# A change to a kernel

A Trainium2 kernel in raw Bass. Each change is traced through the code before it is run; then its result is given, and at the end why.

## The inputs

From the reference program:

~~~python
kernel_name = 'mk_decoder_preln_d4_seqx_r8_040d6f'
~~~

The reference program's inputs, by name, type and shape:

~~~text
x: float32 [8, 128, 128]
ctx_1024: float32 [8, 128, 128]
mask_BxS2_bf1: bool [8, 128]
L0_attn_ln_w: float32 [128]
L0_attn_ln_b: float32 [128]
L0_attn_W_in: float32 [128, 512]
L0_attn_conv_w: float32 [256, 1, 4]
L0_attn_conv_b: float32 [256]
L0_attn_W_xproj: float32 [256, 136]
L0_attn_W_dt: float32 [8, 256]
L0_attn_b_dt: float32 [256]
L0_attn_A_log: float32 [256, 64]
L0_attn_D: float32 [256]
L0_attn_W_out: float32 [256, 128]
L0_xattn_W_q: float32 [128, 128]
L0_xattn_W_kv: float32 [128, 256]
L0_xattn_W_c: float32 [128, 128]
L0_ffn_gate_weight: float32 [8, 128]
L0_ffn_w_gate: float32 [8, 64, 128]
L0_ffn_w_up: float32 [8, 64, 128]
L0_ffn_w_down: float32 [8, 128, 64]
L0_ffn_ws_gate: float32 [128, 128]
L0_ffn_ws_up: float32 [128, 128]
L0_ffn_ws_down: float32 [128, 128]
L1_attn_qkv_w: float32 [384, 128]
L1_attn_qkv_b: float32 [384]
L1_attn_proj_w: float32 [128, 128]
L1_attn_proj_b: float32 [128]
L1_attn_rel_pos_emb: float32 [255, 128]
L1_xattn_W: float32 [128, 256]
L1_xattn_b: float32 [128]
L1_ffn_Wg: float32 [128, 16]
L1_ffn_bg: float32 [16]
L1_ffn_bias: float32 [16]
L1_ffn_W1: float32 [16, 128, 256]
L1_ffn_b1: float32 [16, 256]
L1_ffn_W2: float32 [16, 256, 128]
L1_ffn_b2: float32 [16, 128]
L2_attn_wq: float32 [128, 128]
L2_attn_wk: float32 [128, 32]
L2_attn_wv: float32 [128, 32]
L2_attn_wo: float32 [128, 128]
L2_xattn_w_sim: float32 [384]
L2_xattn_b_sim: float32 [1]
L2_xattn_W_qv: float32 [512, 128]
L2_xattn_b_qv: float32 [128]
L2_ffn_ln1_w: float32 [128]
L2_ffn_ln1_b: float32 [128]
L2_ffn_ln2_w: float32 [128]
L2_ffn_ln2_b: float32 [128]
L2_ffn_Wqkv: float32 [128, 384]
L2_ffn_bqkv: float32 [384]
L2_ffn_Wo: float32 [128, 128]
L2_ffn_bo: float32 [128]
L2_ffn_gate_W: float32 [128, 8]
L2_ffn_fc1_w: float32 [8, 512, 128]
L2_ffn_fc1_b: float32 [8, 512]
L2_ffn_fc2_w: float32 [8, 128, 512]
L2_ffn_fc2_b: float32 [8, 128]
L3_attn_W_attn: float32 [128, 256]
L3_attn_b_attn: float32 [256]
L3_attn_W_k2: float32 [128, 128]
L3_attn_b_k2: float32 [128]
L3_attn_W_proj: float32 [128, 128]
L3_attn_b_proj: float32 [128]
L3_xattn_Wq: float32 [128, 128]
L3_xattn_bq: float32 [128]
L3_xattn_Wk: float32 [128, 128]
L3_xattn_bk: float32 [128]
L3_xattn_Wv: float32 [128, 128]
L3_xattn_bv: float32 [128]
L3_xattn_Wo: float32 [128, 128]
L3_xattn_bo: float32 [128]
L3_ffn_shared_up: float32 [512, 128]
L3_ffn_shared_gate: float32 [512, 128]
L3_ffn_shared_down: float32 [128, 512]
L3_ffn_routed_up: float32 [7, 512, 128]
L3_ffn_routed_gate: float32 [7, 512, 128]
L3_ffn_routed_down: float32 [7, 128, 512]
L3_ffn_router_w: float32 [7, 128]
~~~

## The kernel

This version passes the check below. Parts that the changes do not touch are left out, as marked.

~~~python
from contextlib import ExitStack
import numpy as np
import concourse.bass as bass
from concourse import mybir
F32 = mybir.dt.float32
BF16 = mybir.dt.bfloat16
U8 = mybir.dt.uint8
U32 = mybir.dt.uint32
ACT = mybir.ActivationFunctionType
ALU = mybir.AluOpType
AX = mybir.AxisListType
B, S, D = 8, 128, 128
T = B * S
HALF = 512
H, DH = 16, 8
HG = 4
NG = H // HG
# ... lines 18 to 20 left out
INNER, STATE, RANK, TAPS = 256, 64, 8, 4
IC = INNER // 128
FREQ = S // 2 + 1
class Steps:
    def __init__(self, sem):
        self.sem, self.n, self.i, self.k = sem, 0, None, 0
    def inc(self, instruction):
        instruction.then_inc(self.sem, 1)
        if self.i is None:
            self.n += 1
            return self.n
        self.k += 1
        return self.i * self.per + (self.n + self.k)
    def done(self, engine, instruction):
        engine.wait_ge(self.sem, self.inc(instruction))
# ... lines 36 to 42 left out
    def __init__(self, sem, depth, spare=0):
        self.sem, self.depth, self.spare = sem, depth, spare
        self.start = depth + spare
# ... lines 46 to 50 left out
    table, at = {}, 0
# ... lines 52 to 79 left out
ROWS_AT, ROWS_N = layout(ROWS)
# ... lines 81 to 84 left out
        def sb(name, shape, dt=F32):
            return ctx.enter_context(nc.sbuf_tensor(name, shape, dt))
        def sem(name):
            return ctx.enter_context(nc.semaphore(name))
        self.X = sb("X", [S, B, D])
        self.XN = sb("XN", [S, B, D])
        self.XNT = sb("XNT", [D, T])
# ... lines 92 to 110 left out
        self.pe_steps, self.act_steps = Steps(sem("pe_steps")), Steps(sem("act_steps"))
        self.dve_steps, self.pool_steps = Steps(sem("dve_steps")), Steps(sem("pool_steps"))
# ... lines 113 to 122 left out
        self.proj, self.evac = sem("proj"), sem("evac")
        self.n_proj = self.n_evac = self.n_values = 0
# ... lines 125 to 137 left out
        self.sem = sem
    def w(self, name, rows=slice(0, 128)):
        for table, pack in ((MAMBA_AT, self.mamba_pack), (SMALL_AT, self.small_pack)):
            if name in table:
                at, n = table[name]
                return pack[rows, at:at + n]
        raise KeyError(name)
    def row(self, name):
        at, n = ROWS_AT[name]
# ... lines 147 to 165 left out
        def _(pool):
            for ring in m.rings["pool"]:
                pool.sem_inc(ring.sem, ring.start)
            nc.gpsimd.memset(m.neghalf[:], -0.5)
        @block.tensor
        def _(pe):
            for ring in m.rings["tensor"]:
                pe.sem_inc(ring.sem, ring.start)
        @block.scalar
        def _(act):
            for ring in m.rings["scalar"]:
                act.sem_inc(ring.sem, ring.start)
# ... lines 178 to 183 left out
            nc.vector.tensor_copy(m.identb[:], m.w("ident"))
            nc.vector.tensor_tensor(m.select2[:], m.w("ident")[:, 0:STATE], m.w("ident")[:, STATE:], ALU.add)
def norm_stage(nc, m, src, dst, weight=None, bias=None):
    with ExitStack() as ctx:
        norm = Norm(nc, m, ctx, src, dst, weight, bias)
        norm.emit(ctx.enter_context(nc.Block()))
class Norm:
    def __init__(self, nc, m, ctx, src, dst, weight=None, bias=None):
        n = m.n_norm
        m.n_norm += 1
        self.nc, self.m, self.n, self.src, self.dst, self.weight, self.bias = nc, m, n, src, dst, weight, bias
        self.stats = ctx.enter_context(nc.sbuf_tensor(f"stats{n}", [S, B, 6], F32))
        self.mv = ctx.enter_context(nc.sbuf_tensor(f"mv{n}", [S, B, 2], F32))
        self.ve = ctx.enter_context(nc.sbuf_tensor(f"ve{n}", [S, B], F32))
        self.rstd = ctx.enter_context(nc.sbuf_tensor(f"rstd{n}", [S, B], F32))
        self.ps = ctx.enter_context(nc.psum_tensor(f"norm_ps{n}", [D, T], F32))
    def emit(self, block, ready=(None, None)):
        nc, m, n, src, dst, ps = self.nc, self.m, self.n, self.src, self.dst, self.ps
        stats, mv, ve, rstd, weight, bias = self.stats, self.mv, self.ve, self.rstd, self.weight, self.bias
        HB = B // 2
# ... lines 204 to 236 left out
        def _(pool):
            for half in range(2):
                bs = slice(half * HB, (half + 1) * HB)
                pool.wait_ge(m.stats_ready, 2 * n + half + 1)
                nc.gpsimd.tensor_tensor(rstd[:, bs], ve[:, bs], m.neghalf[:, bs], ALU.pow).then_inc(m.rstd_ready, 1)
        @block.tensor
        def _(pe):
            for b in range(B):
                pe.wait_ge(m.normed, n * B + b + 1)
                t = nc.tensor.transpose(ps[:, b * S:(b + 1) * S], dst[:, b, :], m.w("ident"))
                if b % 4 == 3:
                    t.then_inc(m.turned, 1)
        @block.scalar
        def _(act):
            act.wait_ge(m.turned, 2 * n + 2)
            copy_turned(nc.scalar, 1)
def project(nc, m, jobs):
    with ExitStack() as ctx:
        ps = [ctx.enter_context(nc.psum_tensor(f"proj_ps{m.n_proj}_{i}", [128, HALF], F32)) for i in range(4)]
        block = ctx.enter_context(nc.Block())
# ... lines 257 to 260 left out
        cols = lambda half: slice(half * HALF, (half + 1) * HALF)
# ... lines 262 to 290 left out
        ps = [[ctx.enter_context(nc.psum_tensor(f"in_ps{call}_{i}_{k}", [128, HALF], F32))
               for k in range(2 if turn else 1)] for i in range(slots)]
# ... lines 293 to 296 left out
        block = ctx.enter_context(nc.Block())
# ... lines 298 to 301 left out
        cols = lambda half: slice(half * HALF, (half + 1) * HALF)
# ... lines 303 to 363 left out
def attend(nc, m, QT, KT, V, O, bias=None, token_masks=None):
# ... lines 365 to 367 left out
    scale = float(DH) ** -0.5
    with ExitStack() as ctx:
        sb = lambda name, shape, dt=F32: ctx.enter_context(nc.sbuf_tensor(f"{name}_a{call}", shape, dt))
# ... lines 371 to 379 left out
        block = ctx.enter_context(nc.Block())
        ident = m.w("ident")
# ... lines 382 to 390 left out
        def _(pool):
            with pool.Fori(0, B // 2) as i:
                for lane in range(2):
                    pool.wait_ge(m.scored.sem, i * SC + (U0 + NG * lane + NG))
                    at = bass.ds(i * (2 * S) + lane * S, S)
# ... lines 396 to 402 left out
        def _(pe):
            def score(i, u):
# ... lines 405 to 410 left out
                if token_masks is not None:
                    qm, km = token_masks
                    at = bass.ds(i * (2 * S) + u // NG * S, S)
# ... lines 414 to 480 left out
        def _(act):
            def exp(i, u):
                n = i * SC + (U0 + u)
                act.wait_ge(m.shifted.sem, m.shifted.ended(n))
                nc.scalar.activation(shifted[u % 4][:], shifted[u % 4][:], ACT.Exp,
                                     scale=scale).then_inc(m.exped.sem, 1)
# ... lines 487 to 499 left out
def out_project(nc, m, O, weight, bias_row=None, bias_times=1.0, target=None, norm=None):
    Y = m.X if target is None else target
    n = m.n_tail
    m.n_tail += 1
    with ExitStack() as ctx:
        OT = ctx.enter_context(nc.sbuf_tensor(f"OT{n}", [D, T], F32))
        ps = ctx.enter_context(nc.psum_tensor(f"tail_t{n}", [D, T], F32))
        py = ctx.enter_context(nc.psum_tensor(f"tail_y{n}", [S, B, D], F32))
        norm = Norm(nc, m, ctx, *(norm or (m.X, m.XN)))
        block = ctx.enter_context(nc.Block())
        ready = []
# ... lines 511 to 513 left out
        halves = [slice(0, HALF), slice(HALF, T)]
        @block.tensor
        def _(pe):
            for b in range(B):
                t = nc.tensor.transpose(ps[:, b * S:(b + 1) * S], O[:, b, :], m.w("ident"))
                if b % 4 == 3:
                    t.then_inc(m.proj, 1)
            for b in range(B):
# ... lines 522 to 524 left out
                if b % 4 == 3:
                    t.then_inc(m.proj, 1)
        @block.scalar
        def _(act):
            for half in range(2):
                act.wait_ge(m.proj, base_p + half + 1)
                nc.scalar.activation(OT[:, halves[half]], ps[:, halves[half]], ACT.Copy).then_inc(m.evac, 1)
        @block.vector
        def _(dve):
            if bias_row is not None:
                m.dve_steps.done(dve, nc.vector.scalar_tensor_tensor(
                    out=Y[:], in0=bcast_mid(bias_row, B), scalar=bias_times, in1=Y[:], op0=ALU.mult, op1=ALU.add))
            for half in range(2):
                dve.wait_ge(m.proj, base_p + 3 + half)
                bs = slice(4 * half, 4 * half + 4)
                ready.append((m.dve_steps.sem, m.dve_steps.inc(
# ... lines 541 to 552 stand in the diff
                                                             "table_stored"))
        widened, cleared = m.sem("mask_widened"), m.sem("masks_cleared")
        tab = m.dram["rel_table"]
        @block.sync
        def _(sp):
            sp.wait_ge(copied, 1)
            sp.dma_start(tab, tableT[:]).then_inc(stored, 16)
            sp.wait_ge(stored, 16)
            sp.dma_start(m.pos_bias[:], bass.AP(tab.tensor, tab.offset, [[1, S], [2 * S, H], [1, S]])
                         ).then_inc(m.bias_loaded, 16)
        @block.vector
        def _(dve):
# ... lines 565 to 569 left out
            nc.vector.tensor_reduce(table[:], m.rel[:].rearrange("p c (h d) -> p c h d", h=H), AX.X,
                                    ALU.add).then_inc(summed, 1)
        @block.tensor
        def _(pe):
            pe.wait_ge(summed, 1)
# ... lines 575 to 584 stand in the diff
            act.wait_ge(widened, 1)
            nc.scalar.activation(m.q_mask[0:1, :], mask[0:1, :], ACT.Copy)
            nc.scalar.activation(m.k_mask[0:1, :], mask[0:1, :], ACT.Copy, scale=BIG)
        @block.gpsimd
        def _(pool):
            pool.wait_ge(widened, 1)
# ... lines 591 to 605 stand in the diff
        def _(pe):
            for b in range(B):
                for k, (source, w) in enumerate(terms):
                    t = nc.tensor.matmul(py[:, b, :], source(b), w, start=(k == 0), stop=(k == len(terms) - 1))
                if b % 4 == 3:
                    t.then_inc(m.proj, 1)
        @block.vector
        def _(dve):
# ... lines 614 to 617 left out
            for half in range(2):
                dve.wait_ge(m.proj, base + half + 1)
                bs = slice(4 * half, 4 * half + 4)
                ready.append((m.dve_steps.sem, m.dve_steps.inc(
# ... lines 622 to 624 left out
def mamba_stage(nc, m):
    norm_stage(nc, m, m.X, m.XN)
    norm_stage(nc, m, m.XN, m.O, m.w("ln_w"), m.w("ln_b"))
    with ExitStack() as outer:
        sb = lambda name, shape, dt=F32: outer.enter_context(nc.sbuf_tensor(name, shape, dt))
        u = sb("u", [128, IC, T])
        gate = sb("gate", [128, IC, T])
        delta = sb("delta", [128, IC, T])
        du = sb("du", [128, IC, T])
# ... lines 634 to 757 stand in the diff
    h = [[sb(f"h{c}{p}", [128, T]) for p in range(2)] for c in range(IC)]
    hC = [[sb(f"hC{c}{p}", [128, T]) for p in range(2)] for c in range(IC)]
    Cs = [sb(f"Cs{p}", [128, T]) for p in range(2)]
# ... lines 761 to 767 stand in the diff
    fed, scanned, weighed = Ring(m.sem("fed"), 4), Ring(m.sem("scanned"), 4), Ring(m.sem("c_weighed"), 4)
    first_summed, others_summed, summed1 = m.sem("first_summed"), m.sem("others_summed"), m.sem("summed1")
    halves = [slice(0, HALF), slice(HALF, T)]
    with nc.Block() as block:
        @block.gpsimd
        def _(pool):
            for ring in (weighed,):
                pool.sem_inc(ring.sem, ring.start)
            for c in range(IC):
# ... lines 777 to 783 stand in the diff
                pe.sem_inc(ring.sem, ring.start)
        @block.scalar
        def _(act):
            for ring in (c_copied, decayed):
                act.sem_inc(ring.sem, ring.start)
        @block.vector
        def _(dve):
            for ring in (fed, scanned):
                dve.sem_inc(ring.sem, ring.start)
            dve.sem_inc(first_summed, 1)
    with nc.Block() as block:
        @block.tensor
        def _(pe):
            def spread(out, n, c):
                for half in range(2):
                    for part, row in ((m.select2[:, bass.ds(n, 1)], BC[c]),
                                      (m.identb[:, bass.ds(n + c * STATE, 1)], BC[2])):
# ... lines 801 to 813 stand in the diff
                    if k != 2:
                        pe.wait_ge(weighed.sem, i * (2 * PASS) + (2 * k + 1))
                        add(0, p).then_inc(others_summed, 1)
                    pe.wait_ge(fed.sem, i * (2 * PASS) + (2 * k + 4))
                    spread(Bp, n, 0).then_inc(spread_b.sem, 1)
                    pe.wait_ge(c_copied.sem, n + 2)
                    spread(Cp, n, 1).then_inc(spread_c.sem, 1)
                    pe.wait_ge(weighed.sem, i * (2 * PASS) + (2 * k + 2))
                    add(1, p).then_inc(summed1, 1)
# ... lines 823 to 830 stand in the diff
                for k in range(PASS):
                    n, p = i * PASS + k, k % 2
                    for c in range(IC):
                        use = i * (2 * PASS) + (2 * k + c)
                        act.wait_ge(scanned.sem, scanned.free(use))
                        nc.scalar.activation(
                            decay[c][p][:, :, 1:S], delta[:, c, :].rearrange("p (b s) -> p b s", b=B)[:, :, 1:S],
                            ACT.Exp, scale=A[:, c, bass.ds(n, 1)]).then_inc(decayed.sem, 1)
                        if c == 0:
                            act.wait_ge(spread_c.sem, spread_c.ended(n))
                            act.wait_ge(weighed.sem, i * (2 * PASS) + (2 * k + 2))
                            nc.scalar.activation(Cs[p][:], Cp[:], ACT.Copy).then_inc(c_copied.sem, 1)
        @block.vector
        def _(dve):
            with dve.Fori(0, STATE // PASS) as i:
                for k in range(PASS):
                    n, p = i * PASS + k, k % 2
                    dve.wait_ge(spread_b.sem, spread_b.ended(n))
                    for c in range(IC):
                        use = i * (2 * PASS) + (2 * k + c)
                        dve.wait_ge(scanned.sem, scanned.ended(use) - 2)
                        nc.vector.tensor_tensor(inp[c][:], du[:, c, :], Bp[:], ALU.mult).then_inc(fed.sem, 1)
                    for c in range(IC):
                        use = i * (2 * PASS) + (2 * k + c)
# ... lines 855 to 858 left out
                            h[c][p][:], decay[c][p][:].rearrange("p b s -> p (b s)"), inp[c][:], 0.0,
                            ALU.mult, ALU.add).then_inc(scanned.sem, 1)
                    if k == 1:
# ... lines 862 to 871 stand in the diff
                for k in range(PASS):
                    n, p = i * PASS + k, k % 2
                    pool.wait_ge(c_copied.sem, c_copied.ended(n))
                    for c in range(IC):
                        use = i * (2 * PASS) + (2 * k + c)
                        pool.wait_ge(scanned.sem, scanned.ended(use))
                        if c == 1:
                            pool.wait_ge(summed1, n + 1)
                        elif k == 2:
                            pool.wait_ge(first_summed, i + 2)
                        else:
                            pool.wait_ge(others_summed, i * (PASS - 1) + (k + 1 - k // 2))
                        nc.gpsimd.tensor_tensor(hC[c][p][:], h[c][p][:], Cs[p][:], ALU.mult).then_inc(weighed.sem, 1)
    ps_ctx.close()
class Route:
    def __init__(self, nc, m, ctx, E, weight, kind, comb, rows=()):
        self.nc, self.m, self.E, self.weight, self.kind, self.comb, self.rows = nc, m, E, weight, kind, comb, rows
# ... lines 889 to 891 left out
        sb = lambda name, shape, dt=F32: ctx.enter_context(nc.sbuf_tensor(f"{name}_r{n}", shape, dt))
# ... lines 893 to 895 left out
        self.ps = ctx.enter_context(nc.psum_tensor(f"logits{n}", [S, B, EP], F32))
    def emit(self, block):
        nc, m, n, E, EP, kind, comb = self.nc, self.m, self.n, self.E, self.EP, self.kind, self.comb
        val, eq, best, index, indexf = self.val, self.eq, self.best, self.index, self.indexf
        wt, tmp, ps = self.wt, self.tmp, self.ps
# ... lines 901 to 955 left out
        def _(pe):
            for b in range(B):
                t = nc.tensor.matmul(ps[:, b, 0:E], m.XNT[:, b * S:(b + 1) * S], self.weight, start=True, stop=True)
            t.then_inc(m.logits_done, 1)
# ... lines 960 to 971 left out
def expert_stage(nc, m, layer, routed, FC, kind, func, weights, rows=(), b2=None, gated=False, last=False):
    E = 8 if gated else routed
    EP = 16 if E > 8 else 8
# ... lines 975 to 980 left out
    F = FC * 128
    down = 2 * F if gated else F
    with ExitStack() as ctx:
        sb = lambda name, shape, dt=F32: ctx.enter_context(nc.sbuf_tensor(f"{name}_e{call}", shape, dt))
        comb = sb("comb", [S, B, EP])
        route = Route(nc, m, ctx, routed, m.w(f"{layer}_router"), kind, comb[:], rows)
        W = [sb(f"W{i}", [128, down + F + (0 if gated else FC)]) for i in range(2)]
        hid = [sb(f"hid{i}", [128, FC, HALF]) for i in range(2)]
        silu = [sb(f"silu{i}", [128, HALF]) for i in range(2)]
        G = [ctx.enter_context(nc.psum_tensor(f"G{call}_{i}", [128, HALF], F32)) for i in range(2)]
        U = [ctx.enter_context(nc.psum_tensor(f"U{call}_{i}", [128, HALF], F32)) for i in range(2)] if gated else G
        Y = [ctx.enter_context(nc.psum_tensor(f"Y{call}_{i}", [S, B // 2, D], F32)) for i in range(2)]
        norm = None if last else Norm(nc, m, ctx, m.X, m.XN)
        block = ctx.enter_context(nc.Block())
# ... lines 995 to 998 left out
        def _(sp):
            with sp.Fori(0, E // 2) as i:
                for e in range(2):
                    sp.wait_ge(m.y_done.sem, i * 4 + m.y_done.ended(S0 + 2 * e - 3))
                    sp.dma_start(W[e][:], weights[bass.ds(i * 2 + e, 1)].squeeze(0)).then_inc(m.w_loaded[e], 16)
        @block.tensor
        def _(pe):
            with pe.Fori(0, E // 2) as i:
                def up(s):
# ... lines 1008 to 1010 left out
                    for fc in range(FC):
                        u = unit(i, s, fc)
                        pe.wait_ge(m.act_done.sem, m.act_done.free(u + U0))
                        at = slice(fc * 128, (fc + 1) * 128)
                        cols = slice(half * HALF, (half + 1) * HALF)
                        t = nc.tensor.matmul(G[fc % 2][:], W[e][:, at], m.XNT[:, cols], start=True, stop=True)
                        if gated:
                            pe.wait_ge(m.h_done.sem, m.h_done.free(u + H0))
                            at = slice(F + fc * 128, F + (fc + 1) * 128)
# ... lines 1020 to 1079 left out
        done = m.added.ended(8 * (E0 + E) - 1)
        ready = ((m.added.sem, done - 4), (m.added.sem, done))
# ... lines 1082 to 1091 left out
                    t = nc.tensor.transpose(norm.ps[0:EP, b * S:(b + 1) * S], comb[:, b, :], m.w("ident"))
# ... lines 1093 to 1103 left out
            def _(act):
                for half in range(2):
                    act.wait_ge(m.comb_turned, k + half + 1)
                    cols = slice(half * HALF, (half + 1) * HALF)
                    nc.scalar.activation(combT[:, cols], norm.ps[0:EP, cols], ACT.Copy).then_inc(m.comb_copied, 1)
# ... lines 1109 to 1122 left out
    cols = lambda half: slice(half * HALF, (half + 1) * HALF)
    with ExitStack() as ctx:
        sb = lambda name, shape, dt=F32: ctx.enter_context(nc.sbuf_tensor(f"{name}_f0", shape, dt))
# ... lines 1126 to 1128 left out
        at = lambda c: slice(c * 128, (c + 1) * 128)
# ... lines 1130 to 1164 left out
            def _(act):
                for u, (c, half) in enumerate(units):
                    act.wait_ge(m.proj, base_p + u + 1)
                    nc.scalar.activation(hid[:, c, cols(half)], G[u % 2][:], ACT.Silu)
                    nc.scalar.activation(up[:, c, cols(half)], U[u % 2][:], ACT.Copy).then_inc(m.evac, 1)
            @block.gpsimd
            def _(pool):
                for u, (c, half) in enumerate(units):
                    pool.wait_ge(m.evac, base_e + u + 1)
                    x = hid[:, c, cols(half)]
                    nc.gpsimd.tensor_tensor(x, x, up[:, c, cols(half)], ALU.mult).then_inc(hid_ready, 1)
# ... lines 1176 to 1186 left out
        add_products(nc, m, [((lambda b, c=c: hid[:, c, b * S:(b + 1) * S]), wd[:, at(c)]) for c in range(C)])
def cross_attention0(nc, m):
    with ExitStack() as ctx:
        sb = lambda name, shape, dt=F32: ctx.enter_context(nc.sbuf_tensor(f"{name}_x0", shape, dt))
# ... lines 1191 to 1199 left out
        sb = lambda name, shape, dt=F32: ctx.enter_context(nc.sbuf_tensor(f"{name}_a1", shape, dt))
# ... lines 1201 to 1203 left out
        bias = sb("bias", [S, H, S])
        ps_ctx = ExitStack()
        ps = [ps_ctx.enter_context(nc.psum_tensor(f"bias_ps{g}", [S, HALF], F32)) for g in range(NG)]
        base = m.n_proj
# ... lines 1208 to 1210 left out
            def _(dve):
                dve.wait_ge(m.bias_loaded, 16)
                nc.vector.scalar_tensor_tensor(out=m.pos_bias[:], in0=m.pos_bias[:], scalar=float(DH) ** 0.5,
                                               in1=bcast_mid(m.w("causal_flip"), H), op0=ALU.mult,
                                               op1=ALU.add).then_inc(m.bias_scaled, 1)
            @block.tensor
            def _(pe):
                pe.wait_ge(m.bias_scaled, 1)
                for g in range(NG):
                    nc.tensor.matmul(ps[g][:], m.w("flip"), m.pos_bias[:, g * BN:(g + 1) * BN, :], start=True,
                                     stop=True).then_inc(m.proj, 1)
            @block.scalar
            def _(act):
                for g in range(NG):
                    act.wait_ge(m.proj, base + g + 1)
                    nc.scalar.activation(bias[:, g * BN:(g + 1) * BN, :], ps[g][:].rearrange("p (h k) -> p h k", h=BN),
                                         ACT.Copy)
# ... lines 1228 to 1230 left out
        attend(nc, m, QT, KT, V, m.O, bias=lambda g: bias[:, g * HG:(g + 1) * HG, :])
# ... lines 1232 to 1237 left out
            def _(dve):
                m.dve_steps.done(dve, nc.vector.tensor_reduce(
                    mean[:], m.CT[:].rearrange("p (b s) -> p b s", b=B), AX.X, ALU.add))
                nc.vector.tensor_scalar(mean[:], mean[:], 1.0 / S, None, ALU.mult)
# ... lines 1242 to 1249 left out
        sb = lambda name, shape, dt=F32: ctx.enter_context(nc.sbuf_tensor(f"{name}_a2", shape, dt))
# ... lines 1251 to 1255 left out
        attend(nc, m, QT, KT, V, m.O, bias=m.causal)
# ... lines 1257 to 1259 left out
        sb = lambda name, shape, dt=F32: outer.enter_context(nc.sbuf_tensor(f"{name}_x2", shape, dt))
# ... lines 1261 to 1265 left out
        steps = m.dve_steps
        halves = [slice(0, HALF), slice(HALF, T)]
# ... lines 1268 to 1306 left out
                    nc.tensor.transpose(small[0:B, 128:256], best[:], m.w("ident")).then_inc(m.proj, 2)
                @block.scalar
                def _(act):
                    act.wait_ge(steps.sem, v["shift"])
                    nc.scalar.activation(P[:], P[:], ACT.Exp).then_inc(m.evac, 1)
                    act.wait_ge(steps.sem, v["bshift"])
                    nc.scalar.activation(batt[:], batt[:], ACT.Exp).then_inc(m.evac, 1)
# ... lines 1314 to 1323 left out
                    nc.tensor.transpose(small[:, 0:B], batt[:], m.w("ident", slice(0, B))[:, 0:B]).then_inc(m.proj, 1)
                    for b in range(B):
                        t = nc.tensor.transpose(pt[:, b * S:(b + 1) * S], P[:, b, :], m.w("ident"))
# ... lines 1327 to 1361 left out
        add_products(nc, m, [((lambda b, f=f: f[:, b * S:(b + 1) * S]), w[:, k * D:(k + 1) * D])
                             for k, f in enumerate((m.XNT, F2, F3, F4))], bias_row=m.row("L2x_b"))
# ... lines 1364 to 1366 left out
        sb = lambda name, shape, dt=F32: ctx.enter_context(nc.sbuf_tensor(f"{name}_b2", shape, dt))
# ... lines 1368 to 1371 left out
        attend(nc, m, QT, KT, V, m.O, bias=m.causal)
# ... lines 1373 to 1376 left out
        def _(dve):
            nc.vector.tensor_tensor(m.X[:], m.X[:], m.XN[:], ALU.add)
# ... lines 1379 to 1382 left out
        sb = lambda name, shape, dt=F32: ctx.enter_context(nc.sbuf_tensor(f"{name}_a3", shape, dt))
# ... lines 1384 to 1387 left out
        attend(nc, m, QT, KT, V, m.O, bias=m.causal)
# ... lines 1389 to 1394 left out
                def _(pe):
                    for b in range(B):
                        t = nc.tensor.transpose(later[0:S - 1, b, :], m.XNT[:, b * S + 1:(b + 1) * S], m.w("ident"))
                    t.then_inc(m.proj, 1)
                @block.vector
                def _(dve):
                    dve.wait_ge(m.proj, base + 1)
                    v4 = lambda a: a.rearrange("p b (h d) -> p b h d", h=H)
                    for b in range(B):
                        heads = lambda a: a[0:S - 1, b, :].rearrange("p (h d) -> p h d", h=H)
                        nc.vector.tensor_tensor(V[0:S - 1, b, :, 0:DH], heads(later), heads(m.O), ALU.subtract)
# ... lines 1406 to 1408 left out
            def _(dve):
                nc.vector.scalar_tensor_tensor(out=m.O[:], in0=O2[:], scalar=m.w("row1"), in1=m.O[:], op0=ALU.mult,
                                               op1=ALU.add)
# ... lines 1412 to 1493 left out
            def _(act):
                act.wait_ge(steps.sem, v["shift"])
                nc.scalar.activation(wt[:], wt[:], ACT.Exp).then_inc(m.evac, 2)
# ... lines 1497 to 1508 left out
        def _(pe):
            for b in range(B):
                t = nc.tensor.matmul(ps[:, b, :], source[:, b * S:(b + 1) * S], weight, start=True, stop=True)
                if b % 4 == 3:
                    t.then_inc(m.proj, 1)
        @block.vector
        def _(dve):
            for half in range(2):
                dve.wait_ge(m.proj, base + half + 1)
                bs = slice(4 * half, 4 * half + 4)
                nc.vector.tensor_tensor(out[:, bs, :], ps[:, bs, :], bcast_mid(bias_row, B // 2), ALU.add)
# ... lines 1520 to 1530 left out
            def _(sp):
                if stages < 3:
                    sp.wait_ge(m.bias_loaded, 16)
                sp.dma_start(dram["out"], m.X[:]).then_inc(m.stored, 16)
                sp.wait_ge(m.stored, 16)
# ... lines 1536 to 1639 left out
def kernel(**inputs):
# ... lines 1641 to 1654 left out
    dram = {name: nc.dram_tensor(name, list(v.shape), mybir.dt.from_np(v.dtype), kind="ExternalInput").ap()
            for name, v in arrays.items()}
    dram["rel_table"] = nc.dram_tensor("rel_table", [H, 2 * S], F32, kind="Internal").ap()
# ... lines 1658 to 1661 left out
~~~

## The check

Each version is built for the chip and then run in the instruction-level simulator with its race detector on. The run must end, and the outputs must be finite and agree with the reference within bounds. A version can fail by a data race, a semaphore race, a deadlock, NaN or inf, wrong values, a read of memory that it has not written, or a refusal by the build. The simulator fills memory that was never written with NaN and refuses most reads of bytes that still belong to an earlier tile. The race detector takes semaphore waits and drains, with what follows from them, as order. Queue order serves between TensorE's matmuls and transposes, except in the row-tile case below; on another engine it does not order a compute instruction's write after an earlier compute instruction's read, whatever the distance. It also counts as data races, when nothing orders them, two engines on one PSUM bank and 32-partition quadrant, reads included; two matmuls from different row tiles of one tiling mode into one bank and quadrant; and two Pool instructions in which different Q7 cores both read or both write the same 16 partitions, the cores being counted from each operand's start partition. A wait on an engine's compute instruction covers its earlier compute instructions. Most reads of SBUF or PSUM bytes last written under another tensor's name are refused, padding included.

## Change 1, to the kernel above

~~~diff
--- before.py
+++ after.py
@@ -541,12 +541,11 @@
                     nc.vector.tensor_tensor(Y[:, bs, :], Y[:, bs, :], py[:, bs, :], ALU.add))))
         norm.emit(block, ready)
 class EarlyWork:
-    def __init__(self, nc, m, ctx):
-        self.nc, self.m = nc, m
+    def __init__(self, nc, m, ctx, ps):
+        self.nc, self.m, self.ps = nc, m, ps[0:H, 0:2 * S]
         self.table = ctx.enter_context(nc.sbuf_tensor("table", [128, 2, H], F32))
         self.tableT = ctx.enter_context(nc.sbuf_tensor("tableT", [H, 2 * S], F32))
         self.mask = m.O[:].rearrange("p b d -> p (b d)")
-        self.ps = ctx.enter_context(nc.psum_tensor("table_ps", [H, 2 * S], F32))
     def emit(self, block):
         nc, m, table, tableT, mask, ps = self.nc, self.m, self.table, self.tableT, self.mask, self.ps
         summed, turned, copied, stored = (m.sem(n) for n in ("table_summed", "table_turned", "table_copied",
@@ -575,10 +574,11 @@
             for c in range(2):
                 t = nc.tensor.transpose(ps[:, c * 128:(c + 1) * 128], table[:, c, :], m.w("ident"))
             t.then_inc(turned, 1)
+            pe.wait_ge(copied, 1)
         @block.scalar
         def _(act):
             act.wait_ge(turned, 1)
-            nc.scalar.activation(tableT[:], ps[:], ACT.Copy).then_inc(copied, 1)
+            nc.scalar.activation(tableT[:], ps, ACT.Copy).then_inc(copied, 1)
             act.wait_ge(m.loaded_rest, 96)
             nc.scalar.activation(mask, m.mask8[:], ACT.Copy).then_inc(widened, 1)
             act.wait_ge(cleared, 1)
@@ -591,15 +591,12 @@
             view = mask.rearrange("p (b s) -> p b s", b=B)
             for out, name in ((m.masked_cos, "rope0c"), (m.masked_sin, "rope0s")):
                 nc.gpsimd.tensor_tensor(out[:], view, bcast_mid(m.w(name), B), ALU.mult)
-def add_products(nc, m, terms, extra=None, bias_row=None, norm=True, early=False):
+def add_products(nc, m, terms, extra=None, bias_row=None, norm=True):
     with ExitStack() as ctx:
         py = ctx.enter_context(nc.psum_tensor(f"sum_y{m.n_proj}", [S, B, D], F32))
         norm = Norm(nc, m, ctx, m.X, m.XN) if norm else None
-        early = EarlyWork(nc, m, ctx) if early else None
         block = ctx.enter_context(nc.Block())
         ready = []
-        if early is not None:
-            early.emit(block)
         base = m.n_proj
         m.n_proj += 2
         @block.tensor
@@ -634,124 +631,198 @@
         A = sb("A", [128, IC, STATE])
         BC = [sb(f"BC{i}", [2 * STATE, T], BF16) for i in range(3)]
         y = sb("y", [128, IC, T])
-        with ExitStack() as ctx:
-            pre = lambda name, shape, dt=F32: ctx.enter_context(nc.sbuf_tensor(name, shape, dt))
-            padded = [pre(f"padded{c}", [128, B, S + TAPS - 1]) for c in range(IC)]
-            conv = pre("conv", [128, IC, T])
-            BCf = pre("BCf", [2 * STATE, T])
-            dt_low = pre("dt_low", [RANK, T])
-            conv_w = m.w("conv_w").rearrange("p (c k) -> p c k", c=IC)
-            with nc.Block() as block:
-                @block.gpsimd
-                def _(pool):
+        mamba_inputs(nc, m, u, gate, delta, du, A, BC, y)
+        Y = [outer.enter_context(nc.psum_tensor(f"Y{c}", [128, T], F32)) for c in range(IC)]
+        scan_block(nc, m, outer, delta, du, A, BC, y, Y)
+        mamba_output(nc, m, gate, y, Y)
+def mamba_inputs(nc, m, u, gate, delta, du, A, BC, y):
+    with ExitStack() as ctx:
+        sb = lambda name, shape, dt=F32: ctx.enter_context(nc.sbuf_tensor(name, shape, dt))
+        ps = lambda name, rows=128: ctx.enter_context(nc.psum_tensor(name, [rows, HALF], F32))
+        padded = [sb(f"padded{c}", [128, B, S + TAPS - 1]) for c in range(IC)]
+        conv = sb("conv", [128, IC, T])
+        BCf, dt_low = sb("BCf", [2 * STATE, T]), sb("dt_low", [RANK, T])
+        low, e, w, ln_w = (sb(name, [128, IC, T]) for name in ("low", "e", "w", "ln_w_"))
+        rest, mid = sb("rest", [2 * STATE, T]), sb("mid", [2 * STATE, T], BF16)
+        Xp, Gp, Dp = ([ps(f"{name}{c}") for c in range(IC)] for name in ("Xp", "Gp", "Dp"))
+        BCp, DTp = ps("BCp"), ps("DTp", RANK)
+        (pads_ready, x_done, x_copied, g_done, g_copied, conv_done, u_ready, dt_done, dt_copied, bc_done, bc_copied,
+         delta_done, delta_copied, low_ready, e_ready, w_ready, ln_ready, delta_ready, high_ready, rest_ready,
+         mid_ready) = (m.sem(f"mamba_{n}") for n in (
+             "pads_ready", "x_done", "x_copied", "g_done", "g_copied", "conv_done", "u_ready", "dt_done", "dt_copied",
+             "bc_done", "bc_copied", "delta_done", "delta_copied", "low_ready", "e_ready", "w_ready", "ln_ready",
+             "delta_ready", "high_ready", "rest_ready", "mid_ready"))
+        is_b, is_c = slice(0, STATE), slice(STATE, 2 * STATE)
+        conv_w = m.w("conv_w").rearrange("p (c k) -> p c k", c=IC)
+        W_in, W_dt = m.w("W_in"), m.w("W_dt", slice(0, RANK))
+        W_x = m.w("W_xproj").rearrange("p (c n) -> p c n", c=IC)
+        cols = [slice(0, HALF), slice(HALF, T)]
+        HB = B // 2
+        halves = range(2)
+        block = ctx.enter_context(nc.Block())
+        @block.tensor
+        def _(pe):
+            for ps, at, done, copied in ((Xp, 0, x_done, x_copied), (Gp, INNER, g_done, g_copied)):
+                for h in halves:
                     for c in range(IC):
-                        nc.gpsimd.memset(padded[c][:, :, 0:TAPS - 1], 0.0)
-            W_in = m.w("W_in")
-            jobs = [((lambda half, c=c: padded[c][:, 4 * half:4 * half + 4, TAPS - 1:]),
-                     [W_in[:, c * 128:(c + 1) * 128]], [m.XNT[:]], None) for c in range(IC)]
-            jobs += [(gate[:, c, :], [W_in[:, INNER + c * 128:INNER + (c + 1) * 128]], [m.XNT[:]], None, ACT.Silu)
-                     for c in range(IC)]
-            project(nc, m, jobs)
-            with nc.Block() as block:
-                @block.vector
-                def _(dve):
-                    for k in range(TAPS):
-                        for c in range(IC):
-                            out = conv[:, c, :].rearrange("p (b s) -> p b s", b=B)
-                            tap = padded[c][:, :, k:k + S]
-                            if k == 0:
-                                t = nc.vector.tensor_scalar(out, tap, conv_w[:, c, 0:1], m.w("conv_b")[:, c:c + 1],
-                                                            ALU.mult, ALU.add)
-                            else:
-                                t = nc.vector.scalar_tensor_tensor(out=out, in0=tap, scalar=conv_w[:, c, k:k + 1],
-                                                                   in1=out, op0=ALU.mult, op1=ALU.add)
-                            v = m.dve_steps.inc(t)
-                        dve.wait_ge(m.dve_steps.sem, v)
-                v_conv = m.dve_steps.n
-                @block.scalar
-                def _(act):
-                    act.wait_ge(m.dve_steps.sem, v_conv)
-                    nc.scalar.activation(u[:], conv[:], ACT.Silu)
-            W_x = m.w("W_xproj").rearrange("p (c n) -> p c n", c=IC)
-            project(nc, m, [(dt_low[:], [W_x[:, c, 0:RANK] for c in range(IC)], [u[:, c, :] for c in range(IC)], None),
-                            (BCf[:], [W_x[:, c, RANK:] for c in range(IC)], [u[:, c, :] for c in range(IC)], None)])
-            W_dt = m.w("W_dt", slice(0, RANK))
-            project(nc, m, [(delta[:, c, :], [W_dt[:, c * 128:(c + 1) * 128]], [dt_low[:]], m.w("b_dt")[:, c:c + 1])
-                            for c in range(IC)])
-            softplus_and_split(nc, m, delta, u, du, A, BC, BCf, ctx)
-        scan_block(nc, m, outer, delta, du, A, BC, y)
-        with nc.Block() as block:
-            @block.vector
-            def _(dve):
+                        if h:
+                            pe.wait_ge(copied, c + 1)
+                        weight = W_in[:, at + c * 128:at + (c + 1) * 128]
+                        nc.tensor.matmul(ps[c][:], weight, m.XNT[:, cols[h]], start=True, stop=True).then_inc(done, 1)
+            for h in halves:
+                pe.wait_ge(u_ready, h + 1)
+                if h:
+                    pe.wait_ge(bc_copied, 1)
+                for ps, at, done in ((DTp, slice(0, RANK), dt_done), (BCp, slice(RANK, RANK + 2 * STATE), bc_done)):
+                    for c in range(IC):
+                        t = nc.tensor.matmul(ps[:], W_x[:, c, at], u[:, c, cols[h]], start=(c == 0), stop=(c == IC - 1))
+                    t.then_inc(done, 1)
+                pe.wait_ge(dt_copied, h + 1)
+                if h:
+                    pe.wait_ge(delta_copied, IC)
                 for c in range(IC):
-                    v = m.dve_steps.inc(nc.vector.scalar_tensor_tensor(
-                        out=y[:, c, :], in0=u[:, c, :], scalar=m.w("Dskip")[:, c:c + 1], in1=y[:, c, :],
-                        op0=ALU.mult, op1=ALU.add))
-                dve.wait_ge(m.dve_steps.sem, v)
-                nc.vector.tensor_tensor(y[:], y[:], gate[:], ALU.mult)
-        W_out = m.w("W_out").rearrange("p (c n) -> p c n", c=IC)
-        add_products(nc, m, [((lambda b, c=c: y[:, c, b * S:(b + 1) * S]), W_out[:, c, :]) for c in range(IC)],
-                     extra=m.XN[:], early=True)
-def softplus_and_split(nc, m, delta, u, du, A, BC, BCf, ctx):
-    pre = lambda name, shape, dt=F32: ctx.enter_context(nc.sbuf_tensor(name, shape, dt))
-    low, e, w, ln_w = (pre(name, [128, IC, T]) for name in ("low", "e", "w", "ln_w_"))
-    rest, mid = pre("rest", [2 * STATE, T]), pre("mid", [2 * STATE, T], BF16)
-    e_ready, w_ready, ln_ready, low_ready = (m.sem(n) for n in ("e_ready", "w_ready", "ln_ready", "low_ready"))
-    high_ready, rest_ready, mid_ready = (m.sem(n) for n in ("high_ready", "rest_ready", "mid_ready"))
-    is_b, is_c = slice(0, STATE), slice(STATE, 2 * STATE)
-    with nc.Block() as block:
+                    nc.tensor.matmul(Dp[c][:], W_dt[:, c * 128:(c + 1) * 128], dt_low[:, cols[h]], start=True,
+                                     stop=True).then_inc(delta_done, 1)
+        @block.scalar
+        def _(act):
+            for h in halves:
+                for c in range(IC):
+                    act.wait_ge(x_done, h * IC + c + 1)
+                    nc.scalar.activation(padded[c][:, h * HB:(h + 1) * HB, TAPS - 1:],
+                                         Xp[c][:].rearrange("p (b s) -> p b s", b=HB), ACT.Copy).then_inc(x_copied, 1)
+            for h in halves:
+                for c in range(IC):
+                    act.wait_ge(g_done, h * IC + c + 1)
+                    nc.scalar.activation(gate[:, c, cols[h]], Gp[c][:], ACT.Silu).then_inc(g_copied, 1)
+            for h in halves:
+                act.wait_ge(conv_done, (h + 1) * IC)
+                nc.scalar.activation(u[:, :, cols[h]], conv[:, :, cols[h]], ACT.Silu).then_inc(u_ready, 1)
+                act.wait_ge(dt_done, h + 1)
+                nc.scalar.activation(dt_low[:, cols[h]], DTp[:], ACT.Copy).then_inc(dt_copied, 1)
+                act.wait_ge(bc_done, h + 1)
+                nc.scalar.activation(BCf[:, cols[h]], BCp[:], ACT.Copy).then_inc(bc_copied, 1)
+                for c in range(IC):
+                    act.wait_ge(delta_done, h * IC + c + 1)
+                    nc.scalar.activation(delta[:, c, cols[h]], Dp[c][:], ACT.Identity,
+                                         bias=m.w("b_dt")[:, c:c + 1]).then_inc(delta_copied, 1)
+            act.wait_ge(bc_copied, 2)
+            for rows, out in ((is_b, BC[0]), (is_c, BC[1])):
+                nc.scalar.activation(out[rows, :], BCf[rows, :], ACT.Copy).then_inc(high_ready, 1)
+            for h in halves:
+                act.wait_ge(low_ready, h + 1)
+                nc.scalar.activation(e[:, :, cols[h]], low[:, :, cols[h]], ACT.Exp).then_inc(e_ready, 1)
+            a = A[:].rearrange("p c n -> p (c n)")
+            m.act_steps.done(act, nc.scalar.activation(a, m.w("A_log"), ACT.Exp))
+            nc.scalar.activation(a, a, ACT.Copy, scale=-1.0)
+            for h in halves:
+                act.wait_ge(w_ready, h + 1)
+                nc.scalar.activation(ln_w[:, :, cols[h]], w[:, :, cols[h]], ACT.Ln).then_inc(ln_ready, 1)
+            act.wait_ge(rest_ready, 2)
+            nc.scalar.activation(mid[:], rest[:], ACT.Copy).then_inc(mid_ready, 1)
+            act.wait_ge(u_ready, 2)
+            nc.scalar.activation(y[:, 0, :], u[:, 0, :], ACT.Copy, scale=m.w("Dskip")[:, 0:1])
+            act.wait_ge(mid_ready, 1)
+            nc.scalar.activation(BC[0][is_c, :], mid[is_b, :], ACT.Copy)
+            nc.scalar.activation(BC[1][is_b, :], mid[is_c, :], ACT.Copy)
         @block.vector
         def _(dve):
             steps = m.dve_steps
-            both = range(IC)
-            for c in both:
-                nc.vector.scalar_tensor_tensor(out=low[:, c, :], in0=delta[:, c, :], scalar=-1.0, in1=delta[:, c, :],
+            dve.wait_ge(pads_ready, IC)
+            for h in halves:
+                for k in range(TAPS):
+                    for c in range(IC):
+                        if k == 0:
+                            dve.wait_ge(x_copied, h * IC + c + 1)
+                        else:
+                            dve.wait_ge(steps.sem, steps.n - IC + 1)
+                        out = conv[:, c, cols[h]].rearrange("p (b s) -> p b s", b=HB)
+                        tap = padded[c][:, h * HB:(h + 1) * HB, k:k + S]
+                        if k == 0:
+                            t = nc.vector.tensor_scalar(out, tap, conv_w[:, c, 0:1], m.w("conv_b")[:, c:c + 1],
+                                                        ALU.mult, ALU.add)
+                        else:
+                            t = nc.vector.scalar_tensor_tensor(out=out, in0=tap, scalar=conv_w[:, c, k:k + 1],
+                                                               in1=out, op0=ALU.mult, op1=ALU.add)
+                        if k == TAPS - 1:
+                            t.then_inc(conv_done, 1)
+                        else:
+                            steps.inc(t)
+            at = lambda a, h: a[:, :, cols[h]]
+            for h in halves:
+                dve.wait_ge(delta_copied, (h + 1) * IC)
+                nc.vector.scalar_tensor_tensor(out=at(low, h), in0=at(delta, h), scalar=-1.0, in1=at(delta, h),
                                                op0=ALU.mult, op1=ALU.min).then_inc(low_ready, 1)
-            for c in both:
-                dve.wait_ge(e_ready, c + 1)
-                nc.vector.tensor_scalar(w[:, c, :], e[:, c, :], 1.0, None, ALU.add).then_inc(w_ready, 1)
-            for c in both:
-                dve.wait_ge(w_ready, c + 1)
-                v = steps.inc(nc.vector.scalar_tensor_tensor(out=low[:, c, :], in0=w[:, c, :], scalar=-1.0,
-                                                             in1=e[:, c, :], op0=ALU.add, op1=ALU.subtract))
-            for c in both:
-                dve.wait_ge(steps.sem, v - 1 + c)
-                dve.wait_ge(ln_ready, c + 1)
-                steps.inc(nc.vector.tensor_tensor(low[:, c, :], ln_w[:, c, :], low[:, c, :], ALU.subtract))
-            for c in both:
-                dve.wait_ge(steps.sem, v + 1 + c)
-                steps.inc(nc.vector.scalar_tensor_tensor(out=delta[:, c, :], in0=delta[:, c, :], scalar=0.0,
-                                                         in1=low[:, c, :], op0=ALU.max, op1=ALU.add))
-            for c in both:
-                dve.wait_ge(steps.sem, v + 3 + c)
-                nc.vector.tensor_tensor(du[:, c, :], delta[:, c, :], u[:, c, :], ALU.mult)
-        @block.scalar
-        def _(act):
-            steps = m.act_steps
-            for rows, out in ((is_b, BC[0]), (is_c, BC[1])):
-                nc.scalar.activation(out[rows, :], BCf[rows, :], ACT.Copy).then_inc(high_ready, 1)
-            a = A[:].rearrange("p c n -> p (c n)")
-            steps.done(act, nc.scalar.activation(a, m.w("A_log"), ACT.Exp))
-            nc.scalar.activation(a, a, ACT.Copy, scale=-1.0)
-            for c in range(IC):
-                act.wait_ge(low_ready, c + 1)
-                nc.scalar.activation(e[:, c, :], low[:, c, :], ACT.Exp).then_inc(e_ready, 1)
-            for c in range(IC):
-                act.wait_ge(w_ready, c + 1)
-                nc.scalar.activation(ln_w[:, c, :], w[:, c, :], ACT.Ln).then_inc(ln_ready, 1)
-            act.wait_ge(rest_ready, 2)
-            nc.scalar.activation(mid[:], rest[:], ACT.Copy).then_inc(mid_ready, 1)
-            act.wait_ge(mid_ready, 1)
-            nc.scalar.activation(BC[0][is_c, :], mid[is_b, :], ACT.Copy)
-            nc.scalar.activation(BC[1][is_b, :], mid[is_c, :], ACT.Copy)
+            for h in halves:
+                dve.wait_ge(e_ready, h + 1)
+                nc.vector.tensor_scalar(at(w, h), at(e, h), 1.0, None, ALU.add).then_inc(w_ready, 1)
+            v = []
+            for h in halves:
+                dve.wait_ge(w_ready, h + 1)
+                v.append(steps.inc(nc.vector.scalar_tensor_tensor(out=at(low, h), in0=at(w, h), scalar=-1.0, in1=at(e, h),
+                                                                  op0=ALU.add, op1=ALU.subtract)))
+            for h in halves:
+                dve.wait_ge(steps.sem, v[h])
+                dve.wait_ge(ln_ready, h + 1)
+                v[h] = steps.inc(nc.vector.tensor_tensor(at(low, h), at(ln_w, h), at(low, h), ALU.subtract))
+            for h in halves:
+                dve.wait_ge(steps.sem, v[h])
+                nc.vector.scalar_tensor_tensor(out=at(delta, h), in0=at(delta, h), scalar=0.0, in1=at(low, h),
+                                               op0=ALU.max, op1=ALU.add).then_inc(delta_ready, 1)
+            dve.wait_ge(delta_ready, 2)
+            nc.vector.tensor_tensor(at(du, 1), at(delta, 1), at(u, 1), ALU.mult)
         @block.gpsimd
         def _(pool):
+            for c in range(IC):
+                nc.gpsimd.memset(padded[c][:, :, 0:TAPS - 1], 0.0).then_inc(pads_ready, 1)
+            nc.gpsimd.tensor_tensor(m.X[:], m.X[:], m.XN[:], ALU.add)
+            pool.wait_ge(u_ready, 2)
+            nc.gpsimd.tensor_scalar(y[:, 1, :], u[:, 1, :], m.w("Dskip")[:, 1:2], None, ALU.mult)
             for k, (rows, high) in enumerate(((is_b, BC[0]), (is_c, BC[1]))):
                 pool.wait_ge(high_ready, k + 1)
                 nc.gpsimd.tensor_tensor(rest[rows, :], BCf[rows, :], high[rows, :], ALU.subtract).then_inc(rest_ready, 1)
+            pool.wait_ge(delta_ready, 1)
+            nc.gpsimd.tensor_tensor(du[:, :, cols[0]], delta[:, :, cols[0]], u[:, :, cols[0]], ALU.mult)
             pool.wait_ge(mid_ready, 1)
             nc.gpsimd.tensor_tensor(BC[2][:], rest[:], mid[:], ALU.subtract)
-def scan_block(nc, m, outer, delta, du, A, BC, y):
+def mamba_output(nc, m, gate, y, Y):
+    W_out = m.w("W_out").rearrange("p (c n) -> p c n", c=IC)
+    with ExitStack() as ctx:
+        py = ctx.enter_context(nc.psum_tensor("mamba_y", [S, B, D], F32))
+        norm = Norm(nc, m, ctx, m.X, m.XN)
+        early = EarlyWork(nc, m, ctx, norm.ps)
+        gated = m.sem("mamba_gated")
+        block = ctx.enter_context(nc.Block())
+        base = m.n_proj
+        m.n_proj += 2
+        ready = []
+        @block.vector
+        def _(dve):
+            for half in range(2):
+                at = slice(half * HALF, (half + 1) * HALF)
+                v = m.dve_steps.inc(nc.vector.tensor_tensor(y[:, 0, at], y[:, 0, at], Y[0][:, at], ALU.add))
+                nc.vector.tensor_tensor(y[:, 1, at], Y[1][:, at], gate[:, 1, at], ALU.mult).then_inc(gated, 1)
+                dve.wait_ge(m.dve_steps.sem, v)
+                nc.vector.tensor_tensor(y[:, 0, at], y[:, 0, at], gate[:, 0, at], ALU.mult).then_inc(gated, 1)
+        early.emit(block)
+        @block.tensor
+        def _(pe):
+            for b in range(B):
+                if b % 4 == 0:
+                    pe.wait_ge(gated, 2 * (b // 4 + 1))
+                for c in range(IC):
+                    t = nc.tensor.matmul(py[:, b, :], y[:, c, b * S:(b + 1) * S], W_out[:, c, :], start=(c == 0),
+                                         stop=(c == IC - 1))
+                if b % 4 == 3:
+                    t.then_inc(m.proj, 1)
+        @block.vector
+        def _(dve):
+            for half in range(2):
+                dve.wait_ge(m.proj, base + half + 1)
+                bs = slice(4 * half, 4 * half + 4)
+                ready.append((m.dve_steps.sem, m.dve_steps.inc(
+                    nc.vector.tensor_tensor(m.X[:, bs, :], m.X[:, bs, :], py[:, bs, :], ALU.add))))
+        norm.emit(block, ready)
+def scan_block(nc, m, outer, delta, du, A, BC, y, Y):
     sb = lambda name, shape, dt=F32: outer.enter_context(nc.sbuf_tensor(name, shape, dt))
     decay = [[sb(f"decay{c}{p}", [128, B, S]) for p in range(2)] for c in range(IC)]
     inp = [sb(f"inp{c}", [128, T]) for c in range(IC)]
@@ -761,7 +832,6 @@
     ps_ctx = ExitStack()
     Bp = ps_ctx.enter_context(nc.psum_tensor("Bp", [128, T], F32))
     Cp = ps_ctx.enter_context(nc.psum_tensor("Cp", [128, T], F32))
-    Y = [ps_ctx.enter_context(nc.psum_tensor(f"Y{c}", [128, T], F32)) for c in range(IC)]
     PASS = 4
     spread_b, spread_c = Ring(m.sem("spread_b"), 1), Ring(m.sem("spread_c"), 1)
     c_copied, decayed = Ring(m.sem("c_copied"), 2), Ring(m.sem("decayed"), 4)
@@ -777,7 +847,6 @@
                 for p in range(2):
                     nc.gpsimd.memset(decay[c][p][:], 0.0)
                     nc.gpsimd.memset(hC[c][p][:], 0.0)
-            nc.gpsimd.memset(y[:, 0, :], 0.0)
         @block.tensor
         def _(pe):
             for ring in (spread_b, spread_c):
@@ -801,13 +870,15 @@
                         t = nc.tensor.matmul(out[:, halves[half]], part.to_broadcast([128, 128]),
                                              row[:, halves[half]], start=(row is BC[c]), stop=(row is BC[2]))
                 return t
-            def add(c, p, start=False, stop=False):
+            def add(c, p, stop=False):
                 for half in range(2):
                     t = nc.tensor.matmul(Y[c][:, halves[half]], m.w("ident"), hC[c][p][:, halves[half]],
-                                         start=start, stop=stop, skip_group_check=True)
+                                         start=False, stop=stop, skip_group_check=True)
                 return t
-            for c in range(IC):
-                add(c, 1, start=True)
+            for c, first in ((0, hC[0][1][:]), (1, y[:, 1, :])):
+                for half in halves:
+                    nc.tensor.matmul(Y[c][:, half], m.w("ident"), first[:, half], start=True, stop=False,
+                                     skip_group_check=True)
             with pe.Fori(0, STATE // PASS) as i:
                 for k in range(PASS):
                     n, p = i * PASS + k, k % 2
@@ -823,8 +894,7 @@
             pe.wait_ge(weighed.sem, 2 * STATE + weighed.depth)
             for c in range(IC):
                 add(c, 0)
-                t = add(c, 1, stop=True)
-            t.then_inc(summed1, 1)
+                add(c, 1, stop=True)
         @block.scalar
         def _(act):
             with act.Fori(0, STATE // PASS) as i:
@@ -862,10 +932,6 @@
                         dve.wait_ge(weighed.sem, i * (2 * PASS) + (2 * k - 1 + weighed.depth))
                         dve.wait_ge(first_summed, i + 1)
                         nc.vector.tensor_tensor(y[:, 0, :], y[:, 0, :], hC[0][0][:], ALU.add).then_inc(first_summed, 1)
-            dve.wait_ge(first_summed, STATE // PASS + 1)
-            dve.wait_ge(summed1, STATE + 1)
-            nc.vector.tensor_tensor(y[:, 0, :], y[:, 0, :], Y[0][:], ALU.add)
-            nc.vector.tensor_copy(y[:, 1, :], Y[1][:])
         @block.gpsimd
         def _(pool):
             with pool.Fori(0, STATE // PASS) as i:
~~~

### Trace

1. The hunks in order.
 - `EarlyWork` takes `ps[0:H, 0:2 * S]` of a passed PSUM tensor instead of `table_ps`. Its PE part gains `pe.wait_ge(copied, 1)`, and its ACT copy reads `ps` directly.
 - `add_products` loses `early`.
 - The input part of `mamba_stage` becomes one block, `mamba_inputs`. It has 8 PSUM tensors, 21 semaphores, work split by halves of 512 columns, the Dskip term written into `y`, and `m.X += m.XN` on Pool.
 - `mamba_output` is new. It does gating from `Y` in PSUM, then the early work, the W_out products and the norm.
 - `scan_block` takes `Y` from outside. It drops the `y` memset, seeds `Y[1]` from `y[:, 1, :]`, and drops the last `summed1` increment together with the DVE tail that waited for it.

2. PSUM space. `mamba_inputs`: Xp, Gp and Dp hold two tensors each, and BCp and DTp one each, of 512 fp32 = 2 KiB. That is 8 banks. Scan: Y0, Y1, Bp and Cp at 4 KiB are 8 banks. Output: Y0, Y1, `mamba_y` and the norm tensor are again 8 banks. Each total equals the 8 banks of a partition. The SBUF names (padded, conv, BCf, dt_low, low, e, w, ln_w_, rest, mid) have the old shapes, so there is no growth.

3. Can `EarlyWork` lock up or collide in the norm tensor? DVE first does the gating, which waits only on its own step, then the reduction that raises `table_summed`. PE waits for that, transposes into 16 partitions × 256 columns, then waits `copied`. ACT needs only `turned` for that copy. The norm's transposes come later in the PE queue, after `pe.wait_ge(copied, 1)`. No cycle is visible, and the bank is free when it is reused. Lines 565-569 are left out.

4. PE and ACT handshakes in `mamba_inputs`. At h=1, Xp[c] is rewritten after `x_copied >= c + 1`; ACT's increment c+1 is the copy of half 0 of that c. Gp follows the same pattern. DTp at h=1 comes after `dt_copied >= 1`, waited on in h=0. BCp at h=1 comes after `bc_copied >= 1`, and Dp after `delta_copied >= 2`. ACT reads after x_done = 1, 2, 3, 4, matching the PE order h, c. These all hold.

5. The convolution on DVE. The waits are `dve.wait_ge(steps.sem, steps.n - IC + 1)` for k ≥ 1. With IC = 2 this is n-1. Let n0 be the count before half 0.
 - k=0: c0 raises n0+1, c1 raises n0+2.
 - k=1: c0 waits n0+1 (its own k=0) and raises n0+3. c1 waits n0+2 and raises n0+4.
 - k=2: c0 waits n0+3 and raises n0+5. c1 waits n0+4 and raises n0+6.
 - k=3, c0: `steps.n` is n0+6, so it waits n0+5, which is k=2 c0. Correct. It increments `conv_done`, not `steps`, through `if k == TAPS - 1`.
 - k=3, c1: `steps.n` is still n0+6, so the wait is again n0+5. The value wanted is n0+6, the increment of k=2 c1.

6. Does anything else order k=2 c1 before k=3 c1? Both have `in1=out` and `out=out` on `conv[:, 1, cols[h]]`. The second reads and rewrites what the first reads and writes. Between them stands k=3 c0, whose wait is also n0+5. The `x_copied` waits occur only at k=0, and `conv_done` is not waited on by DVE. A wait on k=2 c0 covers earlier instructions, not the later k=2 c1. The Trainium skill's VectorE page says the DRAIN does not make a same-engine read-after-write safe. It also says that one intervening DVE op was measured to remove the stale read, so the data on silicon may be right. The checker, however, does not let DVE queue order place a write after an earlier read at any distance. The write of k=3 c1 over bytes read by k=2 c1 is therefore unordered. Half 1 repeats it: with n1 = n0+6, k=3 c1 waits n1+5 where n1+6 is needed.

7. The rest of the DVE chain. `low` is rewritten after `w_ready`, which follows `e_ready` and so ACT's read of low. The subtract waits v[h] and `ln_ready`, and delta waits v[h]. DVE takes du half 1 after `delta_ready >= 2`, and Pool takes half 0 after 1. These close.

8. Pool neighbours. `tensor_scalar(y[:, 1, :], u[:, 1, :], ...)` starts at partition 0 on all 128 partitions, so core 4 serves partitions 64-79. The following `tensor_tensor(rest[rows, :], BCf[rows, :], ...)` with `is_c` starts at 64. Counted from the start partition, core 0 serves 64-79. Is a wait between them tied to the first? `high_ready` is raised by ACT from BCf and does not depend on Pool's y operation. The du operation after `rest[is_c]` waits `delta_ready >= 1`, which comes from DVE and does not depend on `rest`. So different cores read, and different cores write, the same 16 partitions with no order. In the earlier code the two rest operations put cores 0-3 on different partitions, and the BC[2] operation was held by `mid_ready`, which follows `rest_ready`. The new neighbours have no such link. This is a second fault of the same kind.

9. Scan seeding. `Y[0]` is started from the zeroed `hC[0][1]`, and `Y[1]` from `y[:, 1, :]`, which Pool wrote. `y[:, 0, :]` carries Dskip·u from ACT, and DVE adds `hC[0][0]` to it. The output forms (y0+Y0)·gate0 and Y1·gate1, the old sums. The removed `t.then_inc(summed1, 1)` served only the removed DVE wait, since Pool's largest wait is `n + 1` = 64. The first summed1 increments inside the loop are untouched.

10. Output gating. `gated` reaches 2 after half 0 and 4 after half 1, and PE waits 2 and 4. The y0 multiply waits v, its own addition. `m.X` was extended by XN in the earlier block. The arithmetic is consistent.

11. Weighing. No build refusal, deadlock or wrong sum appears in the printed lines. The convolution wait that is one short, met in half 0 at k=3 c=1, is a fixed count that no schedule repairs. The Pool core overlap comes after it and points the same way. Doubt remains over how the checker treats an in-place pair with one instruction between, but its rule on a write after an earlier read covers it. The forecast is a data race.

Verdict before the run: it fails with a data race (chance of passing: 7 in 100).

### Result

The version failed with a data race.

~~~text
RaceCondition: Single-core race (core 0)
READ(conv) without proper synchronization with prior op WRITE(conv) which is DVE instruction #62, but this READ is only synchronized with DVE instructions through #61.
Prior Instruction I-368 : DVE TensorScalarPtr wait:S[dve_steps]>=36 out=[dt.float32@conv_set+1024:[[2048, 128], [1, 512]]] in=[dt.float32@padded1_set+2:[[1048, 128], [131, 4], [1, 128]], dt.float32@mamba_pack_set+648:[[1568, 128], [1, 1]], dt.float32@conv_set+1024:[[2048, 128], [1, 512]]] op0=AluOpType.mult reverse0=False op1=AluOpType.add reverse1=False apply_transpose=False is_tensor_scalar_addr=False is_scalar_tensor_tensor=True is_tensor_tensor_scan=False negate_second_output=False  update:S[dve_steps]++1
Current Instruction I-372 : DVE TensorScalarPtr wait:S[dve_steps]>=37 out=[dt.float32@conv_set+1024:[[2048, 128], [1, 512]]] in=[dt.float32@padded1_set+3:[[1048, 128], [131, 4], [1, 128]], dt.float32@mamba_pack_set+649:[[1568, 128], [1, 1]], dt.float32@conv_set+1024:[[2048, 128], [1, 512]]] op0=AluOpType.mult reverse0=False op1=AluOpType.add reverse1=False apply_transpose=False is_tensor_scalar_addr=False is_scalar_tensor_tensor=True is_tensor_tensor_scan=False negate_second_output=False  update:S[mamba_conv_done]++1
~~~

## Trying a fix

Step 5 found this race. I-372 is k=3, c=1: it waits `dve_steps` 37, while I-368, the k=2, c=1 op, raises 38, hence "only through #61" against #62. The last tap needs its wait raised by `c`. Step 8's Pool overlap around `rest[is_c]` needs a wait on each side.

~~~diff
--- before.py
+++ after.py
@@ -735,5 +735,5 @@
                             dve.wait_ge(x_copied, h * IC + c + 1)
                         else:
-                            dve.wait_ge(steps.sem, steps.n - IC + 1)
+                            dve.wait_ge(steps.sem, steps.n - IC + 1 + (c if k == TAPS - 1 else 0))
                         out = conv[:, c, cols[h]].rearrange("p (b s) -> p b s", b=HB)
                         tap = padded[c][:, h * HB:(h + 1) * HB, k:k + S]
@@ -777,8 +777,10 @@
             nc.gpsimd.tensor_tensor(m.X[:], m.X[:], m.XN[:], ALU.add)
             pool.wait_ge(u_ready, 2)
-            nc.gpsimd.tensor_scalar(y[:, 1, :], u[:, 1, :], m.w("Dskip")[:, 1:2], None, ALU.mult)
+            m.pool_steps.done(pool, nc.gpsimd.tensor_scalar(y[:, 1, :], u[:, 1, :], m.w("Dskip")[:, 1:2], None,
+                                                            ALU.mult))
             for k, (rows, high) in enumerate(((is_b, BC[0]), (is_c, BC[1]))):
                 pool.wait_ge(high_ready, k + 1)
                 nc.gpsimd.tensor_tensor(rest[rows, :], BCf[rows, :], high[rows, :], ALU.subtract).then_inc(rest_ready, 1)
+            pool.wait_ge(rest_ready, 2)
             pool.wait_ge(delta_ready, 1)
             nc.gpsimd.tensor_tensor(du[:, :, cols[0]], delta[:, :, cols[0]], u[:, :, cols[0]], ALU.mult)
~~~

At k=3 the waits become n0+5 and n0+6, each the k=2 op of its own c, in both halves. Pool finishes the y op, and with it the X addition, before `rest[is_c]`, and both `rest` ops before du. Neither wait depends on later work, so no cycle forms. The risks left are the use of `pool_steps` in left-out lines, the semaphore total, and a race in the scan or output that the first message hid. Chance of passing: 82 in 100.

The patched version passed the check.

The run confirms that the check finds no fault left; the version was not run on a chip. For the check, the raised wait cures the reported race. No run tested the two Pool waits alone, so no run shows that either is needed; by the rule on Q7 cores under "The check" they order the two overlaps of step 8. The y wait stands ahead of `rest[is_b]` too, where the cores already match, and du half 0 now waits for both `rest` operations. The rest of the change stays.

## Why change 1 failed

The deciding rule comes from the message: queue order on DVE does not order this read after the write, even with one instruction between. The previous kernel incremented `m.dve_steps` for every tap and waited for the last `v` after each pair. The Trainium skill's VectorE page measured that one intervening DVE op removes the stale read, and k=3, c=0 stands between, so a chip is likely unharmed by this pair (not run).

On a chip. Only the checker objects to this; by the code and the pages no harm to the result on a chip follows (not run).

The trace in hindsight. The forecast was right, and step 5 decided it. Step 6 rested its conclusion on the write over an earlier read, while the message names the read after the write; both come from the same missing wait, and step 6 had named both accesses. The first run settles that the intervening instruction does not satisfy the checker. The Pool overlap of step 8 was reported in neither run: the first stopped at the convolution, and the patched version already carried `m.pool_steps.done` on the y operation and `pool.wait_ge(rest_ready, 2)` before du. Step 3 left lines 565-569 open, and the patched version passed with them unchanged.

To carry over. When a wait value is computed back from a running count and the last iteration increments another semaphore, recount that last iteration for each lane, or keep the returned value per lane.
